# A change to a kernel

A Trainium2 kernel in Tile for eight cores. Each change is traced through the code before it is run; then its result is given, and at the end why.

## The inputs

From the reference program:

~~~python
kernel_name = 'mk_adaln_d1_jaxref_r4_15fa87'
_drawn_inputs = setup_float32
def setup_float32(seed: int=0):
    np.random.seed(seed)
    _w = jnp.asarray
    def _L0_attn_setup():
        import jax, jax.numpy as jnp
        import numpy as np
        import math
        B, L, D, H = (32, 128, 1024, 32)
        HD = D // H
        key = jax.random.key(0)
        ks = jax.random.split(key, 9)
        s = 1.0 / math.sqrt(D)
        return {'x': jax.random.normal(ks[0], (B, L, D), jnp.float32), 'Wq': jax.random.normal(ks[1], (D, D), jnp.float32) * s, 'bq': jax.random.normal(ks[2], (D,), jnp.float32) * s, 'Wk': jax.random.normal(ks[3], (D, D), jnp.float32) * s, 'bk': jax.random.normal(ks[4], (D,), jnp.float32) * s, 'Wv': jax.random.normal(ks[5], (D, D), jnp.float32) * s, 'bv': jax.random.normal(ks[6], (D,), jnp.float32) * s, 'Wo': jax.random.normal(ks[7], (D, D), jnp.float32) * s, 'bo': jax.random.normal(ks[8], (D,), jnp.float32) * s}
    _L0_attn_in = _L0_attn_setup()
    def _L0_ffn_setup():
        import jax, jax.numpy as jnp
        import numpy as np
        LORA_SCALE = 16.0 / jnp.sqrt(16.0)
        TOP_K = 2
        key = jax.random.key(0)
        k1, k2, k3, k4 = jax.random.split(key, 4)
        B_, S, D, O, E, R = (4, 512, 1024, 1024, 4, 16)
        x = jax.random.normal(k1, (B_, S, D), dtype=jnp.float32)
        router_w = jax.random.normal(k2, (E, D), dtype=jnp.float32) * 0.02
        A = jax.random.normal(k3, (E, R, D), dtype=jnp.float32) * 0.02
        B = jax.random.normal(k4, (O,), dtype=jnp.float32)
        B = jax.random.normal(k4, (E, O, R), dtype=jnp.float32) * 0.02
        return {'x': x, 'router_w': router_w, 'A': A, 'B': B}
    _L0_ffn_in = _L0_ffn_setup()
    _L0_c = _w((lambda *s: np.random.randn(*s).astype(np.float32) * 0.05)(4, 1024))
    _L0_wmod = _w((lambda *s: np.random.randn(*s).astype(np.float32) * 0.05)(1024, 6 * 1024) * 1024 ** (-0.5))
    _d = {'L0_attn_x': _L0_attn_in['x'], 'L0_attn_Wq': _L0_attn_in['Wq'], 'L0_attn_bq': _L0_attn_in['bq'], 'L0_attn_Wk': _L0_attn_in['Wk'], 'L0_attn_bk': _L0_attn_in['bk'], 'L0_attn_Wv': _L0_attn_in['Wv'], 'L0_attn_bv': _L0_attn_in['bv'], 'L0_attn_Wo': _L0_attn_in['Wo'], 'L0_attn_bo': _L0_attn_in['bo'], 'L0_ffn_router_w': _L0_ffn_in['router_w'], 'L0_ffn_A': _L0_ffn_in['A'], 'L0_ffn_B': _L0_ffn_in['B'], 'L0_c': _L0_c, 'L0_wmod': _L0_wmod}
    _x0 = _d['L0_attn_x']
    _d['L0_attn_x'] = jax.random.normal(jax.random.fold_in(jax.random.key(0), 1), (4, 1024, 1024), dtype=_x0.dtype)
    del _x0
    return _d
def setup_float32(seed=0):
    import zlib
    import numpy as np
    out = dict(_drawn_inputs(seed))
    spreads = {}
    factors = {'L0_attn_bq': 61.738, 'L0_attn_bk': 64.0, 'L0_attn_bv': 6.779, 'L0_attn_bo': 7.477}
    for name, (base, spread) in spreads.items():
        noise = np.random.default_rng([zlib.crc32(name.encode()), seed]).standard_normal(out[name].shape)
        drawn = base * np.exp(spread * noise) if base else spread * noise
        out[name] = jnp.asarray(drawn.astype(out[name].dtype))
    for name, factor in factors.items():
        out[name] = (out[name] * factor).astype(out[name].dtype)
    return out
def setup_inputs():
    return {k: jnp.asarray(v).astype(jnp.bfloat16) for k, v in setup_float32(0).items()}
~~~

## The kernel

This version passes the check below.

~~~python
import concourse.bass as bass
from concourse import mybir
from concourse.masks import make_identity
A = mybir.AluOpType
AF = mybir.ActivationFunctionType
BF = mybir.dt.bfloat16
F32 = mybir.dt.float32
G8 = [list(range(8))]
def input_shard_spec():
    batch = ("core_a", "core_b")
    return {
        "L0_attn_x": (batch, None, None),
        "L0_attn_Wq": ("hbm", None),
        "L0_attn_Wk": ("hbm", None),
        "L0_attn_Wv": ("hbm", None),
        "L0_attn_bq": ("hbm",),
        "L0_attn_bk": ("hbm",),
        "L0_attn_bv": ("hbm",),
        "L0_wmod": (None, ("core_a", "core_b", "hbm")),
    }
NC = 4
LORA_SCALE = 4.0
EPS = 1e-5
def kernel(tc, ins, outs):
    nc = tc.nc
    V, S, G, T, SY = nc.vector, nc.scalar, nc.gpsimd, nc.tensor, nc.sync
    x_in = ins["L0_attn_x"]
    out = outs[0]
    pid_s = SY.partition_id()
    half_s = SY.snap(pid_s % 2)
    slot_s = SY.snap((pid_s // 2) * 2)
    pid_v = V.partition_id()
    half_v = V.snap((pid_v % 2) * 128)
    slot_v = V.snap((pid_v // 2) * 2)
    from contextlib import ExitStack
    with ExitStack() as st:
        E = st.enter_context
        const = E(tc.sbuf_pool(name="const", bufs=1))
        keep = E(tc.sbuf_pool(name="keep", bufs=1))
        work = E(tc.sbuf_pool(name="work", bufs=2))
        ppool = E(tc.sbuf_pool(name="ppool", bufs=5))
        small = E(tc.sbuf_pool(name="small", bufs=4))
        dram = E(tc.tile_pool(name="dram", bufs=1, space=bass.MemoryType.DRAM))
        psS = E(tc.psum_pool(name="psS", bufs=2))
        psA = E(tc.psum_pool(name="psA", bufs=2))
        psM = E(tc.psum_pool(name="psM", bufs=2))
        modr = const.tile([128, 8, 6], F32, name="modr")
        at_recv = {}
        for c in range(NC):
            for g in range(4):
                if c < NC - 1:
                    at_recv[c, g] = dram.tile([8, 128, 256], BF, name=f"atr{c}{g}")
                else:
                    at_recv[c, g] = keep.tile([128, 8, 256], BF, name=f"atr{c}{g}")
        o_recv = [dram.tile([8, 128, 1024], BF, name=f"or{c}") for c in range(NC - 1)]
        o_recv.append(keep.tile([128, 8, 1024], BF, name=f"or{NC-1}"))
        S.preload_act_table_set("natural_log_exp_and_others")
        ident = const.tile([128, 128], BF, name="ident")
        make_identity(nc, ident[:])
        ones = const.tile([128, 128], BF, name="ones")
        V.memset(ones[:], 1.0)
        eps = const.tile([128, 1], F32, name="eps")
        V.memset(eps[:], EPS)
        c32 = const.tile([32, 128], BF, name="c32")
        SY.dma_start(out=c32[:], in_=ins["L0_c"].rearrange("b (k p) -> (b k) p", p=128))
        brow = const.tile([16, 128], BF, name="brow")
        S.dma_start(out=brow[0:8, :], in_=ins["L0_attn_bo"].rearrange("(k p) -> k p", p=128))
        S.dma_start(out=brow[8:12, :], in_=ins["L0_attn_bq"].rearrange("(k p) -> k p", p=128))
        bvrow = const.tile([1, 512], BF, name="bvrow")
        S.dma_start(out=bvrow[:], in_=ins["L0_attn_bv"][None, :])
        raw_cm = tc.sbuf_pool(name="raw", bufs=1)
        raw = raw_cm.__enter__()
        wmod = raw.tile([128, 8, 768], BF, name="wmod")
        wmod_v = ins["L0_wmod"].rearrange("(k p) n -> p k n", p=128)
        for h in range(2):
            SY.dma_start(out=wmod[:, 4 * h:4 * h + 4], in_=wmod_v[:, 4 * h:4 * h + 4])
        xt = {}
        def load_x(c):
            xt[c] = work.tile([128, 2, 1024], BF, name="xt")
            SY.dma_start(out=xt[c][:], in_=x_in[0, c * 256:(c + 1) * 256, :].rearrange("(t p) d -> p t d", p=128))
        load_x(0)
        wraw = {}
        for nm in ("q", "k", "v"):
            wraw[nm] = raw.tile([128, 4, 1024], BF, name=f"w{nm}raw")
            SY.dma_start(out=wraw[nm][:], in_=ins[f"L0_attn_W{nm}"].rearrange("(m p) d -> p m d", p=128))
        load_x(1)
        pt = psM.tile([128, 512], BF, name="m", tag="m")
        cs = const.tile([32, 128], BF, name="cs")
        ce = const.tile([32, 128], F32, name="ce")
        S.activation(ce[:], c32[:], AF.Exp, scale=-1.0)
        V.tensor_scalar(ce[:], ce[:], 1.0, None, op0=A.add)
        V.reciprocal(ce[:], ce[:])
        V.tensor_tensor(cs[:], ce[:], c32[:], op=A.mult)
        T.transpose(pt[:, 0:32], cs[:], ident[0:32, 0:32])
        T.transpose(pt[:, 32:44], brow[0:12, :], ident[0:12, 0:12])
        sT = const.tile([128, 4, 8], BF, name="sT")
        V.tensor_copy(sT[:], pt[:, 0:32].rearrange("p (b k) -> p b k", b=4))
        bT = const.tile([128, 12], F32, name="bT")
        V.tensor_copy(bT[:], pt[:, 32:44])
        boT, bqT = bT[:, 0:8], bT[:, 8:12]
        pm = psM.tile([128, 6, 4], F32, name="m", tag="m")
        for j in range(6):
            for k in range(8):
                T.matmul(pm[:, j, :], lhsT=wmod[:, k, j * 128:(j + 1) * 128], rhs=sT[:, :, k],
                         start=(k == 0), stop=(k == 7))
        mods = const.tile([128, 8, 6], F32, name="mods")
        for h in range(2):
            V.tensor_copy(mods[:].rearrange("p (b h) j -> p h b j", h=2)[:, h], pm[:].rearrange("p j b -> p b j"))
        shared = [modr[:]] + [at_recv[c, g][:] for c in range(NC) for g in range(4)] + [o[:] for o in o_recv]
        cc = E(tc.collective(replica_groups=G8, shared_outs=shared, sems=1 + 4 * NC + NC))
        sem_mod = cc.sems[0]
        sem_at = {(c, g): cc.sems[1 + c * 4 + g] for c in range(NC) for g in range(4)}
        sem_o = [cc.sems[1 + 4 * NC + c] for c in range(NC)]
        inc = cc.remote_dma_broadcast_einops(modr[:], mods[:], remote_sem=sem_mod, rearrange="R p S c -> S p R c")
        cc.wait_inc(sem_mod, inc, acquire=[modr[:]])
        mr = modr[:].rearrange("p a b -> p (a b)")
        wT = {nm: keep.tile([128, 8, 512], BF, name=f"w{nm}T") for nm in ("q", "k", "v")}
        ev = [0]
        def evac(dst, src):
            ev[0] += 1
            if ev[0] % 2:
                S.activation(dst, src, AF.Copy)
            else:
                V.tensor_copy(dst, src)
        def w_transpose(nm):
            for kk in range(2):
                p = psS.tile([128, 4, 512], BF, name="s", tag="s")
                for k4 in range(4):
                    for m in range(4):
                        T.transpose(p[:, k4, m * 128:(m + 1) * 128],
                                    wraw[nm][:, m, (kk * 4 + k4) * 128:(kk * 4 + k4 + 1) * 128], ident[:])
                for hh in range(2):
                    evac(wT[nm][:, kk * 4 + hh * 2:kk * 4 + hh * 2 + 2, :], p[:, hh * 2:hh * 2 + 2, :])
        xn = {}
        def layernorm(c):
            xn[c] = work.tile([128, 2, 1024], BF, name="xn")
            for t in range(2):
                stt = small.tile([128, 2, 6], F32, name="stt")
                mv = small.tile([128, 2], F32, name="mv")
                for i in range(2):
                    V.bn_stats(stt[:, i, :], xt[c][:, t, i * 512:(i + 1) * 512])
                V.bn_aggr(mv[:], stt[:])
                rs = small.tile([128, 1], F32, name="rs")
                S.activation(rs[:], mv[:, 1:2], AF.Ln, bias=eps[:])
                S.activation(rs[:], rs[:], AF.Exp, scale=-0.5)
                V.tensor_scalar(xn[c][:, t, :], xt[c][:, t, :], mv[:, 0:1], rs[:], op0=A.subtract, op1=A.mult)
        layernorm(0)
        for nm in ("q", "k", "v"):
            w_transpose(nm)
        sa, sb = mr[:, 0:8], mr[:, 24:32]
        ca1 = const.tile([128, 8], F32, name="ca1")
        V.tensor_scalar(ca1[:], mr[:, 8:16], 1.0, None, op0=A.add)
        hT = {}
        def make_hT(c):
            hT[c] = work.tile([128, 8, 256], BF, name="hT")
            for q in range(2):
                p = psM.tile([128, 4, 256], BF, name="m", tag="m")
                for k4 in range(4):
                    k = q * 4 + k4
                    for t in range(2):
                        T.transpose(p[:, k4, t * 128:(t + 1) * 128], xn[c][:, t, k * 128:(k + 1) * 128], ident[:])
                for k4 in range(4):
                    k = q * 4 + k4
                    if k4 % 2:
                        S.activation(hT[c][:, k, :], p[:, k4, :], AF.Identity, scale=ca1[:, k:k + 1], bias=sa[:, k:k + 1])
                    else:
                        V.tensor_scalar(hT[c][:, k, :], p[:, k4, :], ca1[:, k:k + 1], sa[:, k:k + 1], op0=A.mult, op1=A.add)
        bvB = const.tile([128, 512], F32, name="bvB")
        pb = psM.tile([128, 512], F32, name="m", tag="m")
        T.matmul(pb[:], lhsT=ones[0:1, :], rhs=bvrow[:], start=True, stop=True)
        V.tensor_copy(bvB[:], pb[:])
        qT = keep.tile([128, 4, 1024], BF, name="qT")
        kT = keep.tile([128, 4, 1024], BF, name="kT")
        v_sb = keep.tile([128, 8, 512], BF, name="v_sb")
        def qkv(c):
            cs_ = slice(c * 256, (c + 1) * 256)
            for m in range(4):
                p = psM.tile([128, 2, 256], F32, name="m", tag="m")
                for i, nm in enumerate(("q", "k")):
                    for k in range(8):
                        T.matmul(p[:, i, :], lhsT=wT[nm][:, k, m * 128:(m + 1) * 128], rhs=hT[c][:, k, :],
                                 start=(k == 0), stop=(k == 7))
                V.tensor_scalar(qT[:, m, cs_], p[:, 0, :], bqT[:, m:m + 1], None, op0=A.add)
                V.tensor_copy(kT[:, m, cs_], p[:, 1, :])
            for t in range(2):
                p = psM.tile([128, 512], F32, name="m", tag="m")
                for k in range(8):
                    T.matmul(p[:], lhsT=hT[c][:, k, t * 128:(t + 1) * 128], rhs=wT["v"][:, k, :],
                             start=(k == 0), stop=(k == 7))
                V.tensor_tensor(v_sb[:, c * 2 + t, :], p[:], bvB[:], op=A.add)
        scale = 32 ** -0.5
        def attention(c):
            for g in range(4):
                acc = psA.tile([128, 2, 256], F32, name="acc", tag="a")
                q0 = c * 256
                pend = None
                def av(i, ps_):
                    last = i == c
                    for kk in range(2):
                        kb = 2 * i + kk
                        fin = last and kk == 1
                        if last and kk == 1:
                            pc, qs = slice(256, 384), slice(128, 256)
                        else:
                            pc, qs = slice(kk * 256, kk * 256 + 256), slice(0, 256)
                        for what in range(2):
                            for h in range(4):
                                lhs = v_sb[:, kb, g * 128 + h * 32:g * 128 + h * 32 + 32] if what == 0 else ones[:, 0:32]
                                T.matmul(acc[h * 32:h * 32 + 32, what, qs], lhsT=lhs, rhs=ps_[h // 2][:, h % 2, pc],
                                         start=(kb == 0 and what == 0), stop=fin, skip_group_check=True,
                                         tile_position=(0, h * 32))
                for i in range(c + 1):
                    ps_ = []
                    for hp in range(2):
                        sp = psS.tile([128, 2, 512], F32, name="s", tag="s")
                        for kk in range(2):
                            kb = 2 * i + kk
                            if i == c and kk == 1:
                                so, qs = slice(256, 384), slice(q0 + 128, q0 + 256)
                            else:
                                so, qs = slice(kk * 256, kk * 256 + 256), slice(q0, q0 + 256)
                            for hh in range(2):
                                r = (hp * 2 + hh) * 32
                                T.matmul(sp[:, hh, so], lhsT=kT[r:r + 32, g, kb * 128:(kb + 1) * 128],
                                         rhs=qT[r:r + 32, g, qs], start=True, stop=True, tile_position=(r, 0))
                        pt_ = ppool.tile([128, 2, 512], BF, name="pt")
                        w = 512 if i < c else 384
                        S.activation(pt_[:, :, 0:w], sp[:, :, 0:w], AF.Exp, scale=scale)
                        if i == c:
                            dv = pt_[:].rearrange("p h (b q) -> p h b q", b=2)[:, :, :, 0:128]
                            G.affine_select(out=dv, in_=dv, pattern=[[0, 2], [0, 2], [1, 128]], compare_op=A.is_ge,
                                            fill=0.0, base=0, channel_multiplier=-1)
                        ps_.append(pt_)
                    if pend is not None:
                        av(*pend)
                    pend = (i, ps_)
                av(*pend)
                rl = work.tile([128, 256], F32, name="rl")
                S.activation(rl[:], acc[:, 1, :], AF.Ln)
                S.activation(rl[:], rl[:], AF.Exp, scale=-1.0)
                on = work.tile([128, 256], BF, name="on", bufs=3)
                V.tensor_tensor(on[:], acc[:, 0, :], rl[:], op=A.mult)
                dst = at_recv[c, g]
                pat = "R p q -> S R p q" if c < NC - 1 else "R p q -> S p R q"
                n = cc.remote_dma_broadcast_einops(dst[:], on[:], remote_sem=sem_at[c, g], repeat=pat)
                cc.wait_inc(sem_at[c, g], n, acquire=[dst[:]])
        make_hT(0)
        qkv(0)
        layernorm(1)
        load_x(2)
        make_hT(1)
        attention(0)
        qkv(1)
        layernorm(2)
        load_x(3)
        make_hT(2)
        raw_cm.__exit__(None, None, None)
        raw2 = E(tc.sbuf_pool(name="raw2", bufs=1))
        wo_raw = raw2.tile([128, 8, 1024], BF, name="wo_raw")
        SY.dma_start(out=wo_raw[:], in_=ins["L0_attn_Wo"].rearrange("(o p) d -> p o d", p=128))
        xo = raw2.tile([128, NC, 1024], BF, name="xo")
        SY.dma_start(out=xo[:], in_=x_in[0].rearrange("(c h p) d -> h p c d", c=NC, h=2)[bass.ds(half_s, 1)].rearrange("o p c d -> p (o c) d"))
        ar_raw = raw2.tile([68, 1024], BF, name="ar_raw")
        SY.dma_start(out=ar_raw[0:64, :], in_=ins["L0_ffn_A"].rearrange("e r d -> (e r) d"))
        SY.dma_start(out=ar_raw[64:68, :], in_=ins["L0_ffn_router_w"][:, :])
        b_raw = raw2.tile([128, 8, 4, 16], BF, name="b_raw")
        for e in range(4):
            SY.dma_start(out=b_raw[:, :, e, :], in_=ins["L0_ffn_B"][e].rearrange("(o p) r -> p o r", p=128))
        cb1 = const.tile([128, 8], F32, name="cb1")
        V.tensor_scalar(cb1[:], mr[:, 32:40], 1.0, None, op0=A.add)
        gates = {}
        for nm, off, fac in (("a", 16, 1.0), ("b", 40, LORA_SCALE)):
            sg = const.tile([128, 8], F32, name=f"sg{nm}")
            ab = const.tile([128, 8], F32, name=f"ab{nm}")
            gv = mr[:, off:off + 8]
            V.tensor_scalar(sg[:], gv, 0.0, 2.0, op0=A.is_ge, op1=A.mult)
            V.tensor_scalar(sg[:], sg[:], -1.0, fac, op0=A.add, op1=A.mult)
            V.scalar_tensor_tensor(ab[:], gv, -1.0, gv, op0=A.mult, op1=A.max)
            V.scalar_tensor_tensor(ab[:], ab[:], 0.25, sg[:], op0=A.max, op1=A.mult)
            gates[nm] = ab
        woT = keep.tile([128, 8, 1024], BF, name="woT")
        for o in range(8):
            V.tensor_scalar(wo_raw[:, o, :], wo_raw[:, o, :], gates["a"][:, o:o + 1], None, op0=A.mult)
        def wo_transpose():
            for k in range(8):
                p = psM.tile([128, 1024], BF, name="m", tag="m")
                for o in range(8):
                    T.transpose(p[:, o * 128:(o + 1) * 128], wo_raw[:, o, k * 128:(k + 1) * 128], ident[:])
                V.tensor_copy(woT[:, k, :], p[:])
        bo_b = raw2.tile([1, 1024], BF, name="bo_b")
        aT = const.tile([128, 8, 68], BF, name="aT")
        aTs = const.tile([128, 8, 68], BF, name="aTs")
        biasM = const.tile([128, 68], F32, name="biasM")
        bTs = const.tile([64, 1024], BF, name="bTs")
        def prep_ffn():
            gabo = const.tile([128, 8], F32, name="gabo")
            V.tensor_tensor(gabo[:], gates["a"][:], boT, op=A.mult)
            dg = raw2.tile([128, 8, 128], BF, name="dg")
            for o in range(8):
                V.tensor_scalar(dg[:, o, :], ident[:], gabo[:, o:o + 1], None, op0=A.mult)
            for i in range(2):
                p = psM.tile([128, 512], F32, name="m", tag="m")
                for o in range(4):
                    T.matmul(p[:, o * 128:(o + 1) * 128], lhsT=ones[:], rhs=dg[:, i * 4 + o, :], start=True, stop=True)
                V.tensor_copy(bo_b[:, i * 512:(i + 1) * 512], p[0:1, :])
            p = psM.tile([128, 8, 68], BF, name="m", tag="m")
            for k in range(8):
                T.transpose(p[:, k, :], ar_raw[:, k * 128:(k + 1) * 128], ident[0:68, 0:68])
            V.tensor_copy(aT[:], p[:])
            sbB = raw2.tile([128, 8, 128], BF, name="sbB")
            for k in range(8):
                V.tensor_scalar(aTs[:, k, :], aT[:, k, :], cb1[:, k:k + 1], None, op0=A.mult)
                V.tensor_scalar(sbB[:, k, :], ones[:], sb[:, k:k + 1], None, op0=A.mult)
            p = psM.tile([128, 68], F32, name="m", tag="m")
            for k in range(8):
                T.matmul(p[:], lhsT=sbB[:, k, :], rhs=aT[:, k, :], start=(k == 0), stop=(k == 7))
            V.tensor_copy(biasM[:], p[:])
            bv_ = b_raw[:].rearrange("p o e r -> p o (e r)")
            for o in range(8):
                V.tensor_scalar(bv_[:, o, :], bv_[:, o, :], gates["b"][:, o:o + 1], None, op0=A.mult)
            p = psM.tile([64, 1024], BF, name="m", tag="m")
            for o in range(8):
                T.transpose(p[:, o * 128:(o + 1) * 128], bv_[:, o, :], ident[:])
            V.tensor_copy(bTs[:], p[:])
        iota = const.tile([128, 4], F32, name="iota")
        for e in range(4):
            V.memset(iota[:, e:e + 1], float(e))
        l8s = []
        for i in range(2):
            l8 = const.tile([128, 8], F32, name=f"l8{i}")
            V.memset(l8[:], -3.0e38)
            l8s.append(l8)
        def post(c):
            if c < NC - 1:
                at = work.tile([128, 2, 4, 128], BF, name="at")
                for g in range(4):
                    SY.dma_start(out=at[:, :, g, :],
                                 in_=at_recv[c, g][bass.ds(slot_s, 2), :, bass.ds(half_s * 128, 128)].rearrange("r p q -> p r q"))
            else:
                at = work.tile([128, 2, 4, 128], BF, name="at")
                for g in range(4):
                    V.tensor_copy(at[:, :, g, :], at_recv[c, g][:, bass.ds(slot_v, 2), bass.ds(half_v, 128)])
            x1 = work.tile([128, 1024], F32, name="x1")
            stt = small.tile([128, 2, 6], F32, name="stt")
            for n in range(2):
                p = psM.tile([128, 512], F32, name="m", tag="m")
                T.matmul(p[:], lhsT=ones[0:1, :], rhs=bo_b[:, n * 512:(n + 1) * 512], start=True, stop=False)
                for i, (g, j) in enumerate([(g, j) for g in range(4) for j in range(2)]):
                    T.matmul(p[:], lhsT=at[:, j, g, :], rhs=woT[:, j * 4 + g, n * 512:(n + 1) * 512],
                             start=False, stop=(i == 7))
                V.tensor_tensor(x1[:, n * 512:(n + 1) * 512], p[:], xo[:, c, n * 512:(n + 1) * 512], op=A.add)
                V.bn_stats(stt[:, n, :], x1[:, n * 512:(n + 1) * 512])
            mv = small.tile([128, 2], F32, name="mv")
            V.bn_aggr(mv[:], stt[:])
            rs = small.tile([128, 1], F32, name="rs")
            S.activation(rs[:], mv[:, 1:2], AF.Ln, bias=eps[:])
            S.activation(rs[:], rs[:], AF.Exp, scale=-0.5)
            x2 = work.tile([128, 1024], BF, name="x2")
            V.tensor_scalar(x2[:], x1[:], mv[:, 0:1], rs[:], op0=A.subtract, op1=A.mult)
            p = psM.tile([128, 8, 128], BF, name="m", tag="m")
            for k in range(8):
                T.transpose(p[:, k, :], x2[:, k * 128:(k + 1) * 128], ident[:])
            h2T = work.tile([128, 8, 128], BF, name="h2T")
            V.tensor_copy(h2T[:], p[:])
            p = psM.tile([128, 68], F32, name="m", tag="m")
            for k in range(8):
                T.matmul(p[:], lhsT=h2T[:, k, :], rhs=aTs[:, k, :], start=(k == 0), stop=(k == 7))
            mid = small.tile([128, 64], F32, name="mid")
            l8 = l8s[c % 2]
            V.tensor_tensor(l8[:, 0:4], p[:, 64:68], biasM[:, 64:68], op=A.add)
            V.tensor_tensor(mid[:], p[:, 0:64], biasM[:, 0:64], op=A.add)
            mx = small.tile([128, 8], F32, name="mx")
            ix = small.tile([128, 8], mybir.dt.uint32, name="ix")
            V.max(mx[:], l8[:])
            V.max_index(ix[:], mx[:], l8[:])
            ixf = small.tile([128, 2], F32, name="ixf")
            V.tensor_copy(ixf[:], ix[:, 0:2])
            nm = small.tile([128, 1], F32, name="nm")
            V.tensor_scalar(nm[:], mx[:, 0:1], -1.0, None, op0=A.mult)
            ex = small.tile([128, 4], F32, name="ex")
            S.activation(ex[:], l8[:, 0:4], AF.Exp, bias=nm[:])
            k1 = small.tile([128, 4], F32, name="k1")
            V.tensor_scalar(k1[:], iota[:], ixf[:, 0:1], None, op0=A.is_equal)
            V.scalar_tensor_tensor(k1[:], iota[:], ixf[:, 1:2], k1[:], op0=A.is_equal, op1=A.add)
            gs = small.tile([128, 1], F32, name="gs")
            V.tensor_tensor(k1[:], k1[:], ex[:], op=A.mult)
            V.reduce_sum(gs[:], k1[:], axis=mybir.AxisListType.X)
            V.reciprocal(gs[:], gs[:])
            V.tensor_scalar(k1[:], k1[:], gs[:], None, op0=A.mult)
            gm = small.tile([128, 4, 16], BF, name="gm")
            V.tensor_tensor(gm[:], mid[:].rearrange("p (e r) -> p e r", e=4), k1[:].unsqueeze(2).to_broadcast([128, 4, 16]), op=A.mult)
            p = psM.tile([64, 128], BF, name="m", tag="m")
            T.transpose(p[:], gm[:].rearrange("p e r -> p (e r)"), ident[:])
            gmT = small.tile([64, 128], BF, name="gmT")
            V.tensor_copy(gmT[:], p[:])
            ot = work.tile([128, 1024], BF, name="ot")
            for n in range(2):
                p = psM.tile([128, 512], F32, name="m", tag="m")
                T.matmul(p[:], lhsT=gmT[:], rhs=bTs[:, n * 512:(n + 1) * 512], start=True, stop=True)
                V.tensor_tensor(ot[:, n * 512:(n + 1) * 512], p[:], x1[:, n * 512:(n + 1) * 512], op=A.add)
            dst = o_recv[c]
            pat = "R p q -> S R p q" if c < NC - 1 else "R p q -> S p R q"
            n = cc.remote_dma_broadcast_einops(dst[:], ot[:], remote_sem=sem_o[c], repeat=pat)
            cc.wait_inc(sem_o[c], n, acquire=[dst[:]])
            ov = out.rearrange("b (c h p) d -> c b h p d", c=NC, h=2)[c]
            if c < NC - 1:
                SY.dma_start(out=ov, in_=dst[:].rearrange("(b h) p d -> b h p d", h=2))
            else:
                for i in range(4):
                    SY.dma_start(out=ov[i].rearrange("h p d -> p h d"), in_=dst[:, 2 * i:2 * i + 2, :])
        attention(1)
        qkv(2)
        wo_transpose()
        prep_ffn()
        post(0)
        layernorm(3)
        make_hT(3)
        attention(2)
        qkv(3)
        post(1)
        attention(3)
        post(2)
        post(3)
~~~

## The check

Each version is built for the chip and then run in the instruction-level simulator with its race detector on. The run must end, and the outputs must be finite and agree with the reference within bounds. A version can fail by a data race, a semaphore race, a deadlock, NaN or inf, wrong values, a read of memory that it has not written, or a refusal by the build. The simulator fills memory that was never written with NaN and refuses most reads of bytes that still belong to an earlier tile. Tile gives a tile its slot at its first write; tiles of one tag take their slots in the order in which the code first writes them, while other ready work may be reordered; a deadlock over slots is found when the kernel is built.

## Change 1, to the kernel above

~~~diff
--- before.py
+++ after.py
@@ -30,8 +30,9 @@
     half_s = SY.snap(pid_s % 2)
     slot_s = SY.snap((pid_s // 2) * 2)
     pid_v = V.partition_id()
+    slot_v = V.snap((pid_v // 2) * 2)
     half_v = V.snap((pid_v % 2) * 128)
-    slot_v = V.snap((pid_v // 2) * 2)
+    batch_v = V.snap(pid_v // 2)
     from contextlib import ExitStack
     with ExitStack() as st:
         E = st.enter_context
@@ -44,7 +45,7 @@
         psS = E(tc.psum_pool(name="psS", bufs=2))
         psA = E(tc.psum_pool(name="psA", bufs=2))
         psM = E(tc.psum_pool(name="psM", bufs=2))
-        modr = const.tile([128, 8, 6], F32, name="modr")
+        modall = const.tile([128, 8, 24], F32, name="modall")
         at_recv = {}
         for c in range(NC):
             for g in range(4):
@@ -52,8 +53,15 @@
                     at_recv[c, g] = dram.tile([8, 128, 256], BF, name=f"atr{c}{g}")
                 else:
                     at_recv[c, g] = keep.tile([128, 8, 256], BF, name=f"atr{c}{g}")
-        o_recv = [dram.tile([8, 128, 1024], BF, name=f"or{c}") for c in range(NC - 1)]
-        o_recv.append(keep.tile([128, 8, 1024], BF, name=f"or{NC-1}"))
+        o_recv = [dram.tile([8, 128, 1024], BF, name=f"or{c}") for c in range(2)]
+        o_recv.append(keep.tile([128, 8, 1024], BF, name="or2"))
+        o_recv.append([keep.tile([128, 8, 512], BF, name=f"or3{n}") for n in range(2)])
+        shared = [modall[:]] + [at_recv[c, g][:] for c in range(NC) for g in range(4)]
+        shared += [o[:] for o in o_recv[:3]] + [o[:] for o in o_recv[3]]
+        cc = E(tc.collective(replica_groups=G8, shared_outs=shared, sems=1 + 4 * NC + NC + 1))
+        sem_mod = cc.sems[0]
+        sem_at = {(c, g): cc.sems[1 + c * 4 + g] for c in range(NC) for g in range(4)}
+        sem_o = [cc.sems[1 + 4 * NC + c] for c in range(NC + 1)]
         S.preload_act_table_set("natural_log_exp_and_others")
         ident = const.tile([128, 128], BF, name="ident")
         make_identity(nc, ident[:])
@@ -79,11 +87,10 @@
             xt[c] = work.tile([128, 2, 1024], BF, name="xt")
             SY.dma_start(out=xt[c][:], in_=x_in[0, c * 256:(c + 1) * 256, :].rearrange("(t p) d -> p t d", p=128))
         load_x(0)
-        wraw = {}
-        for nm in ("q", "k", "v"):
-            wraw[nm] = raw.tile([128, 4, 1024], BF, name=f"w{nm}raw")
+        wraw = {nm: raw.tile([128, 4, 1024], BF, name=f"w{nm}raw") for nm in ("q", "k", "v")}
+        def load_w(nm):
             SY.dma_start(out=wraw[nm][:], in_=ins[f"L0_attn_W{nm}"].rearrange("(m p) d -> p m d", p=128))
-        load_x(1)
+        load_w("q")
         pt = psM.tile([128, 512], BF, name="m", tag="m")
         cs = const.tile([32, 128], BF, name="cs")
         ce = const.tile([32, 128], F32, name="ce")
@@ -103,17 +110,18 @@
             for k in range(8):
                 T.matmul(pm[:, j, :], lhsT=wmod[:, k, j * 128:(j + 1) * 128], rhs=sT[:, :, k],
                          start=(k == 0), stop=(k == 7))
-        mods = const.tile([128, 8, 6], F32, name="mods")
-        for h in range(2):
-            V.tensor_copy(mods[:].rearrange("p (b h) j -> p h b j", h=2)[:, h], pm[:].rearrange("p j b -> p b j"))
-        shared = [modr[:]] + [at_recv[c, g][:] for c in range(NC) for g in range(4)] + [o[:] for o in o_recv]
-        cc = E(tc.collective(replica_groups=G8, shared_outs=shared, sems=1 + 4 * NC + NC))
-        sem_mod = cc.sems[0]
-        sem_at = {(c, g): cc.sems[1 + c * 4 + g] for c in range(NC) for g in range(4)}
-        sem_o = [cc.sems[1 + 4 * NC + c] for c in range(NC)]
-        inc = cc.remote_dma_broadcast_einops(modr[:], mods[:], remote_sem=sem_mod, rearrange="R p S c -> S p R c")
-        cc.wait_inc(sem_mod, inc, acquire=[modr[:]])
-        mr = modr[:].rearrange("p a b -> p (a b)")
+        mods = const.tile([128, 24], F32, name="mods")
+        V.tensor_copy(mods[:], pm[:].rearrange("p j b -> p (j b)"))
+        inc = cc.remote_dma_broadcast_einops(modall[:], mods[:], remote_sem=sem_mod, repeat="R p c -> S p R c")
+        cc.wait_inc(sem_mod, inc, acquire=[modall[:]])
+        mrt = const.tile([128, 48], F32, name="mrt")
+        mr = mrt[:]
+        V.tensor_copy(mr.rearrange("p (r j) -> p r j", r=8).unsqueeze(1),
+                      modall[:].rearrange("p r (j b) -> p b r j", b=4)[:, bass.ds(batch_v, 1)])
+        for nm in ("k", "v"):
+            V.tensor_copy(wraw[nm][0:1, 0, 0:1], mods[0:1, 0:1])
+            load_w(nm)
+        load_x(1)
         wT = {nm: keep.tile([128, 8, 512], BF, name=f"w{nm}T") for nm in ("q", "k", "v")}
         ev = [0]
         def evac(dst, src):
@@ -133,7 +141,7 @@
                     evac(wT[nm][:, kk * 4 + hh * 2:kk * 4 + hh * 2 + 2, :], p[:, hh * 2:hh * 2 + 2, :])
         xn = {}
         def layernorm(c):
-            xn[c] = work.tile([128, 2, 1024], BF, name="xn")
+            xn[c] = xt[c]
             for t in range(2):
                 stt = small.tile([128, 2, 6], F32, name="stt")
                 mv = small.tile([128, 2], F32, name="mv")
@@ -161,10 +169,8 @@
                         T.transpose(p[:, k4, t * 128:(t + 1) * 128], xn[c][:, t, k * 128:(k + 1) * 128], ident[:])
                 for k4 in range(4):
                     k = q * 4 + k4
-                    if k4 % 2:
-                        S.activation(hT[c][:, k, :], p[:, k4, :], AF.Identity, scale=ca1[:, k:k + 1], bias=sa[:, k:k + 1])
-                    else:
-                        V.tensor_scalar(hT[c][:, k, :], p[:, k4, :], ca1[:, k:k + 1], sa[:, k:k + 1], op0=A.mult, op1=A.add)
+                    V.tensor_scalar(hT[c][:, k, :], p[:, k4, :], ca1[:, k:k + 1], sa[:, k:k + 1], op0=A.mult, op1=A.add)
+                yield 550
         bvB = const.tile([128, 512], F32, name="bvB")
         pb = psM.tile([128, 512], F32, name="m", tag="m")
         T.matmul(pb[:], lhsT=ones[0:1, :], rhs=bvrow[:], start=True, stop=True)
@@ -172,24 +178,42 @@
         qT = keep.tile([128, 4, 1024], BF, name="qT")
         kT = keep.tile([128, 4, 1024], BF, name="kT")
         v_sb = keep.tile([128, 8, 512], BF, name="v_sb")
+        def proj_qk(c, m):
+            cs_ = slice(c * 256, (c + 1) * 256)
+            p = psM.tile([128, 2, 256], F32, name="m", tag="m")
+            for i, nm in enumerate(("q", "k")):
+                for k in range(8):
+                    T.matmul(p[:, i, :], lhsT=wT[nm][:, k, m * 128:(m + 1) * 128], rhs=hT[c][:, k, :],
+                             start=(k == 0), stop=(k == 7))
+                    if k % 4 == 3:
+                        yield 450
+            V.tensor_scalar(qT[:, m, cs_], p[:, 0, :], bqT[:, m:m + 1], None, op0=A.add)
+            V.tensor_copy(kT[:, m, cs_], p[:, 1, :])
+        def proj_v(c, t):
+            p = psM.tile([128, 512], F32, name="m", tag="m")
+            for k in range(8):
+                T.matmul(p[:], lhsT=hT[c][:, k, t * 128:(t + 1) * 128], rhs=wT["v"][:, k, :],
+                         start=(k == 0), stop=(k == 7))
+                if k % 2 == 1:
+                    yield 450
+            V.tensor_tensor(v_sb[:, c * 2 + t, :], p[:], bvB[:], op=A.add)
         def qkv(c):
-            cs_ = slice(c * 256, (c + 1) * 256)
-            for m in range(4):
-                p = psM.tile([128, 2, 256], F32, name="m", tag="m")
-                for i, nm in enumerate(("q", "k")):
-                    for k in range(8):
-                        T.matmul(p[:, i, :], lhsT=wT[nm][:, k, m * 128:(m + 1) * 128], rhs=hT[c][:, k, :],
-                                 start=(k == 0), stop=(k == 7))
-                V.tensor_scalar(qT[:, m, cs_], p[:, 0, :], bqT[:, m:m + 1], None, op0=A.add)
-                V.tensor_copy(kT[:, m, cs_], p[:, 1, :])
+            yield from proj_qk(c, 0)
             for t in range(2):
-                p = psM.tile([128, 512], F32, name="m", tag="m")
-                for k in range(8):
-                    T.matmul(p[:], lhsT=hT[c][:, k, t * 128:(t + 1) * 128], rhs=wT["v"][:, k, :],
-                             start=(k == 0), stop=(k == 7))
-                V.tensor_tensor(v_sb[:, c * 2 + t, :], p[:], bvB[:], op=A.add)
+                yield from proj_v(c, t)
+            for m in range(1, 4):
+                yield from proj_qk(c, m)
         scale = 32 ** -0.5
-        def attention(c):
+        def attention(c, fillers=(), total=0):
+            slots = 8 * (c + 1)
+            state = [0.0, 0.0]
+            def fill(last=False):
+                state[0] += total / slots
+                while fillers and (last or state[1] < state[0]):
+                    try:
+                        state[1] += next(fillers[0])
+                    except StopIteration:
+                        fillers.pop(0)
             for g in range(4):
                 acc = psA.tile([128, 2, 256], F32, name="acc", tag="a")
                 q0 = c * 256
@@ -231,6 +255,7 @@
                             G.affine_select(out=dv, in_=dv, pattern=[[0, 2], [0, 2], [1, 128]], compare_op=A.is_ge,
                                             fill=0.0, base=0, channel_multiplier=-1)
                         ps_.append(pt_)
+                        fill()
                     if pend is not None:
                         av(*pend)
                     pend = (i, ps_)
@@ -244,16 +269,17 @@
                 pat = "R p q -> S R p q" if c < NC - 1 else "R p q -> S p R q"
                 n = cc.remote_dma_broadcast_einops(dst[:], on[:], remote_sem=sem_at[c, g], repeat=pat)
                 cc.wait_inc(sem_at[c, g], n, acquire=[dst[:]])
-        make_hT(0)
-        qkv(0)
+            fill(last=True)
+        def run(*gens):
+            for g_ in gens:
+                for _ in g_:
+                    pass
+        run(make_hT(0), qkv(0))
         layernorm(1)
         load_x(2)
-        make_hT(1)
-        attention(0)
-        qkv(1)
+        attention(0, [make_hT(1), qkv(1)], 12000)
         layernorm(2)
         load_x(3)
-        make_hT(2)
         raw_cm.__exit__(None, None, None)
         raw2 = E(tc.sbuf_pool(name="raw2", bufs=1))
         wo_raw = raw2.tile([128, 8, 1024], BF, name="wo_raw")
@@ -287,6 +313,7 @@
                 for o in range(8):
                     T.transpose(p[:, o * 128:(o + 1) * 128], wo_raw[:, o, k * 128:(k + 1) * 128], ident[:])
                 V.tensor_copy(woT[:, k, :], p[:])
+                yield 560
         bo_b = raw2.tile([1, 1024], BF, name="bo_b")
         aT = const.tile([128, 8, 68], BF, name="aT")
         aTs = const.tile([128, 8, 68], BF, name="aTs")
@@ -322,6 +349,7 @@
             for o in range(8):
                 T.transpose(p[:, o * 128:(o + 1) * 128], bv_[:, o, :], ident[:])
             V.tensor_copy(bTs[:], p[:])
+            yield 2000
         iota = const.tile([128, 4], F32, name="iota")
         for e in range(4):
             V.memset(iota[:, e:e + 1], float(e))
@@ -340,7 +368,7 @@
                 at = work.tile([128, 2, 4, 128], BF, name="at")
                 for g in range(4):
                     V.tensor_copy(at[:, :, g, :], at_recv[c, g][:, bass.ds(slot_v, 2), bass.ds(half_v, 128)])
-            x1 = work.tile([128, 1024], F32, name="x1")
+            x1 = work.tile([128, 1024], F32, name="x1", bufs=1)
             stt = small.tile([128, 2, 6], F32, name="stt")
             for n in range(2):
                 p = psM.tile([128, 512], F32, name="m", tag="m")
@@ -348,6 +376,8 @@
                 for i, (g, j) in enumerate([(g, j) for g in range(4) for j in range(2)]):
                     T.matmul(p[:], lhsT=at[:, j, g, :], rhs=woT[:, j * 4 + g, n * 512:(n + 1) * 512],
                              start=False, stop=(i == 7))
+                    if i % 2 == 1:
+                        yield 430
                 V.tensor_tensor(x1[:, n * 512:(n + 1) * 512], p[:], xo[:, c, n * 512:(n + 1) * 512], op=A.add)
                 V.bn_stats(stt[:, n, :], x1[:, n * 512:(n + 1) * 512])
             mv = small.tile([128, 2], F32, name="mv")
@@ -355,16 +385,18 @@
             rs = small.tile([128, 1], F32, name="rs")
             S.activation(rs[:], mv[:, 1:2], AF.Ln, bias=eps[:])
             S.activation(rs[:], rs[:], AF.Exp, scale=-0.5)
-            x2 = work.tile([128, 1024], BF, name="x2")
+            x2 = work.tile([128, 1024], BF, name="x2", bufs=1)
             V.tensor_scalar(x2[:], x1[:], mv[:, 0:1], rs[:], op0=A.subtract, op1=A.mult)
             p = psM.tile([128, 8, 128], BF, name="m", tag="m")
             for k in range(8):
                 T.transpose(p[:, k, :], x2[:, k * 128:(k + 1) * 128], ident[:])
-            h2T = work.tile([128, 8, 128], BF, name="h2T")
+            h2T = work.tile([128, 8, 128], BF, name="h2T", bufs=1)
             V.tensor_copy(h2T[:], p[:])
+            yield 600
             p = psM.tile([128, 68], F32, name="m", tag="m")
             for k in range(8):
                 T.matmul(p[:], lhsT=h2T[:, k, :], rhs=aTs[:, k, :], start=(k == 0), stop=(k == 7))
+            yield 300
             mid = small.tile([128, 64], F32, name="mid")
             l8 = l8s[c % 2]
             V.tensor_tensor(l8[:, 0:4], p[:, 64:68], biasM[:, 64:68], op=A.add)
@@ -398,26 +430,29 @@
                 p = psM.tile([128, 512], F32, name="m", tag="m")
                 T.matmul(p[:], lhsT=gmT[:], rhs=bTs[:, n * 512:(n + 1) * 512], start=True, stop=True)
                 V.tensor_tensor(ot[:, n * 512:(n + 1) * 512], p[:], x1[:, n * 512:(n + 1) * 512], op=A.add)
-            dst = o_recv[c]
-            pat = "R p q -> S R p q" if c < NC - 1 else "R p q -> S p R q"
-            n = cc.remote_dma_broadcast_einops(dst[:], ot[:], remote_sem=sem_o[c], repeat=pat)
-            cc.wait_inc(sem_o[c], n, acquire=[dst[:]])
+            yield 500
             ov = out.rearrange("b (c h p) d -> c b h p d", c=NC, h=2)[c]
             if c < NC - 1:
-                SY.dma_start(out=ov, in_=dst[:].rearrange("(b h) p d -> b h p d", h=2))
+                dst = o_recv[c]
+                pat = "R p q -> S R p q" if c < 2 else "R p q -> S p R q"
+                n = cc.remote_dma_broadcast_einops(dst[:], ot[:], remote_sem=sem_o[c], repeat=pat)
+                cc.wait_inc(sem_o[c], n, acquire=[dst[:]])
+                if c < 2:
+                    SY.dma_start(out=ov, in_=dst[:].rearrange("(b h) p d -> b h p d", h=2))
+                else:
+                    for i in range(4):
+                        SY.dma_start(out=ov[i].rearrange("h p d -> p h d"), in_=dst[:, 2 * i:2 * i + 2, :])
             else:
-                for i in range(4):
-                    SY.dma_start(out=ov[i].rearrange("h p d -> p h d"), in_=dst[:, 2 * i:2 * i + 2, :])
-        attention(1)
-        qkv(2)
-        wo_transpose()
-        prep_ffn()
-        post(0)
+                for n in range(2):
+                    dst = o_recv[c][n]
+                    k = cc.remote_dma_broadcast_einops(dst[:], ot[:, n * 512:(n + 1) * 512], remote_sem=sem_o[c + n],
+                                                       repeat="R p q -> S p R q")
+                    cc.wait_inc(sem_o[c + n], k, acquire=[dst[:]])
+                    for i in range(4):
+                        SY.dma_start(out=ov[i, :, :, n * 512:(n + 1) * 512].rearrange("h p d -> p h d"),
+                                     in_=dst[:, 2 * i:2 * i + 2, :])
+        attention(1, [make_hT(2), qkv(2), wo_transpose()], 17000)
         layernorm(3)
-        make_hT(3)
-        attention(2)
-        qkv(3)
-        post(1)
-        attention(3)
-        post(2)
-        post(3)
+        attention(2, [make_hT(3), qkv(3), prep_ffn(), post(0)], 20500)
+        attention(3, [post(1), post(2)], 12000)
+        run(post(3))
~~~

### Trace

1. Hunks in order.
- `slot_v` and `half_v` swap lines; new `batch_v = V.snap(pid_v // 2)`.
- `modr` [128,8,6] becomes `modall` [128,8,24].
- `o_recv[2]` moves from DRAM to SBUF `keep`; `o_recv[3]` becomes two [128,8,512] tiles. The collective opens earlier, with one more semaphore.
- `load_w` is split; k, v and `load_x(1)` move later.
- `mods` becomes [128,24], sent with `repeat`; `mrt` is selected locally; one-element writes into `wraw` are added.
- `xn[c] = xt[c]`; the tag `xn` goes.
- `make_hT`, `qkv`, `wo_transpose`, `prep_ffn` and `post` become generators; `attention` draws them through `fill`.
- `x1`, `x2` and `h2T` get `bufs=1`.
- The tail of `post` sends c=3 as two halves.

2. Modulation layout. `pm` is [128,6,4], written at `pm[:, j, :]`, so `mods[:, j*4+b]` is chunk j of batch b. The send `R p c -> S p R c` gives `modall[p, R, j*4+b]`. The selection `p r (j b) -> p b r j` at `batch_v` has shape [128,1,8,6], and the target with `unsqueeze(1)` has the same. Core 5: the old `mods` gave destination S = 2b+h batch b, so 5 got batch 2; now `batch_v` = 5//2 = 2. `mr[:, r*6+j]` is as before. Core 7 reads b=3, in bounds. The element steps are 24 and 4 inside a partition, legal for VectorE. Values agree.

3. Semaphores. `sems=1 + 4 * NC + NC + 1` = 22. `sem_mod` is 0, `sem_at` 1 to 16, `sem_o` has `range(NC + 1)`: 17 to 21. c=0,1,2 use 17, 18, 19; c=3 uses `sem_o[3]` and `sem_o[4]`, 20 and 21. Each has one broadcast and one `wait_inc` with its returned count. No semaphore serves two waits.

4. Does the early collective leave a destination unlisted? `shared` holds `modall`, 16 `at_recv`, three whole `o_recv` and the two halves. Every `dst[:]` sent to is in it, all from `const`, `keep` or `dram`, which are never closed mid-kernel. The list closes it.

5. Added write `V.tensor_copy(wraw[nm][0:1, 0, 0:1], mods[0:1, 0:1])` precedes `load_w(nm)`, which overwrites the whole tile. Tile tracks the write-after-write, so the DMA waits on the copy; `w_transpose` reads after the DMA. `wraw["q"]` is loaded at once. No stray byte survives.

6. In-place layernorm. For each t both `bn_stats` read the row before `V.tensor_scalar(xn[c][:, t, :], xt[c][:, t, :], ...)`. Output and input are exactly the same bytes. The Trainium skill's page on VectorE perf modes warns about partial overlap with the two ports; with equal start and extent each port overwrites what it itself read. Tag `xt` has 2 slots: `load_x(2)` takes xt[0]'s after `run(make_hT(0), qkv(0))` has written all its readers. `load_x(3)` takes xt[1]'s after `attention(0, [make_hT(1), ...])`, whose `fill(last=True)` exhausts the list. No reader of an old tile comes after its successor's first write.

7. Fillers by hand. `attention(0)`: slots 8, total 12000, so each `fill` adds 1500; make_hT(1) gives 2×550, then qkv(1) steps of 450. Exhausted generators are popped; `last` drains the rest. `attention(1)`: slots 16, 1062 each, make_hT(2), qkv(2), wo_transpose. `attention(2)`: 24 slots; make_hT(3), qkv(3), prep_ffn, post(0). `attention(3)`: post(1), post(2). Producers: `woT` is done in attention(1), before post(0); `bo_b`, `aTs`, `biasM`, `bTs` are made by prep_ffn just ahead of post(0). `layernorm(2)` precedes attention(1), `layernorm(3)` attention(2). kT and qT for c are complete before attention(c).

8. Can interleaving deadlock psM? Attention uses only psS and psA; the generators run one at a time, so a `p` held across `yield 450` meets no other psM allocation. Banks: psS 2×2, psA 2×1, psM 2×1, total 8. Between yields other matmuls hit other banks, so no `start` clears an open group there. In `proj_qk` group q ends before group k starts in the same bank. Closed.

9. `bufs=1` tags. post(2) is entered only after post(1) ends. `x1` of post(1) is last read by its `ot` adds, written before post(2)'s first write of `x1`. The same order holds for `x2` and `h2T`. No cycle.

10. Output tail. c=2: `[128,8,1024]` received as `S p R q`, stored by four DMAs over pairs of R. c=3: each half sends `ot[:, n*512:(n+1)*512]`, stored to `ov[i, :, :, n*512:...]`; R = 2i+h matches batch i, half h. The column halves cover 1024. Rebinding `n` and `k` touches no later use.

11. SBUF space, in bytes per partition with 32-byte padding. keep: 16384 (at) + 32768 (or2, or3) + 24576 + 24576 + 16384 = 114688. work: xt 8192, hT 8192, rl 2048, on 1536, at 4096, x1 4096, x2 2048, h2T 2048, ot 4096 = 36352. ppool 10240. raw 36864 (raw2 is 33792). small 992×4 = 3968. const 10912. Sum 213024. The old sum was 672 smaller, 212352, since the 16384 for or2 is paid back by xn 8192, x1 4096, x2 2048 and h2T 2048. 208 KiB is 212992.

12. So the padded sum stands 32 bytes above 208 KiB. The Trainium skill's SBUF page gives the usable size only as about 208 KiB. Counting the tiny tiles unpadded removes more than 700 bytes from `small` alone. Whether the total fits hinges on the allocator's exact rounding, which the printed lines do not settle; this is a real but undecided risk of a refusal.

13. Weighing. Data flow, slots, semaphores and layouts close by their own lines. The riskiest new access is the `batch_v` selection, closed by the layout `mods[:, j*4+b]`. The only open item is the hairline space total of step 11. The forecast is a pass, with a build refusal for space as the main alternative.

Verdict before the run: it passes the check (chance of passing: 63 in 100).

### Result

The version was refused by the build.

~~~text
ValueError: Not enough space for pool "raw" with 36 kb per partition, max_allocated=0 in MemoryType.SB. There was 35.8125 kb per partition left
Pool allocated at kernel.py:97
~~~

## Trying a fix

Steps 11 and 12 found this space risk. Pool "raw" needs 36 kb, 36864 bytes; 35.8125 kb are left, so 192 are missing. `modall`, `mods` and `mrt` brought 672. Moving the 1088-byte `aT`, used only by `prep_ffn`, into the smaller `raw2` supplies them.

~~~diff
--- before.py
+++ after.py
@@ -316,5 +316,5 @@
                 yield 560
         bo_b = raw2.tile([1, 1024], BF, name="bo_b")
-        aT = const.tile([128, 8, 68], BF, name="aT")
+        aT = raw2.tile([128, 8, 68], BF, name="aT")
         aTs = const.tile([128, 8, 68], BF, name="aTs")
         biasM = const.tile([128, 68], F32, name="biasM")
~~~

`const` shrinks by 1088 bytes, so 36.875 kb stand free for the 36 kb of `raw`. `raw2` grows from 33792 to 34880 bytes, still below 36864. It opens before `aT` is made and stays open through `prep_ffn`, and the readers of `wraw` under it are written earlier. The remaining risk is a fault of order or access in the interleaved code that the refusal hid; nothing in the lines shows one. Chance of passing: 85 in 100.

The patched version passed the check.

The run confirms that the build and the simulated check accept the version with `aT` in `raw2`; the patched version was not run on a chip. The patch cures the fault: 1088 bytes leave `const`, 896 beyond the shortage, and `raw2` at 34880 still takes less than `raw`. It gives up no `bufs` copy and no part of the change. The check reported no other fault once the build went through.

## Why change 1 failed

The deciding rule is that pools open together, with each tile rounded up, must fit one partition. The message enforces it, and the Trainium skill's SBUF page gives 224 KiB less 16 KiB of DMA scratch.

The tiles open beside `raw` come to 176160 bytes by step 11's count. Adding the room that the build reported gives 212832, which is 160 below 208 KiB; the printed lines do not say where those 160 went. By the same count the kernel before the change had 480 bytes spare, and that margin alone protected it.

On a chip. The build refuses this version, so no program exists and nothing reaches a chip.

The trace in hindsight. Steps 12 and 13 went wrong. Step 11 is right throughout: every pool total, the sum 213024 and the growth of 672 recount. Step 12 then weighed against a sum already 32 bytes above 212992 the remark "Counting the tiny tiles unpadded removes more than 700 bytes from `small` alone".

The 720 bytes are real arithmetic, but SBUF tiles are padded to 32 bytes per partition, as step 11 had assumed. A [128, 1] F32 tile such as `rs` therefore takes 32 bytes, not 4. Nothing printed supported the smaller count.

Step 12 also read "about 208 KiB" as if the limit might lie higher. 224 KiB less 16 KiB is 212992, and the build's room was lower still. On the printed figures alone the forecast should have been a refusal. Step 13 inherits the error in its forecast of a pass; its view that data flow, slots, semaphores and layouts close agrees with the pass of the patched version.

To carry over. When a change adds or enlarges SBUF tiles, even where it also frees others, add every pool open at the same time with 32-byte padding, small constants included, and treat a sum above 224 − 16 KiB as a refusal instead of loosening the padding to make it fit.
